# A change to a kernel

A Trainium2 kernel in raw Bass. Each change is traced through the code before it is run; then its result is given, and at the end why.

## The inputs

The reference program's inputs, by name, type and shape:

~~~text
x: float32 [8, 256, 256]
ctx_512: float32 [8, 120, 128]
L0_xattn_Wq: float32 [256, 256]
L0_xattn_bq: float32 [256]
L0_xattn_Wk: float32 [128, 256]
L0_xattn_bk: float32 [256]
L0_xattn_Wv: float32 [128, 256]
L0_xattn_bv: float32 [256]
L0_xattn_Wo: float32 [256, 256]
L0_xattn_bo: float32 [256]
L0_ffn_w_gate: float32 [1024, 256]
L0_ffn_w_up: float32 [1024, 256]
L0_ffn_w_down: float32 [256, 1024]
L1_xattn_ln1_g: float32 [256]
L1_xattn_ln1_b: float32 [256]
L1_xattn_ln2_g: float32 [256]
L1_xattn_ln2_b: float32 [256]
L1_xattn_a1_wq: float32 [16, 256, 32]
L1_xattn_a1_wk: float32 [16, 256, 32]
L1_xattn_a1_wv: float32 [16, 256, 32]
L1_xattn_a1_li1_w: float32 [512, 256]
L1_xattn_a1_li1_b: float32 [256]
L1_xattn_a1_lnx_g: float32 [256]
L1_xattn_a1_lnx_b: float32 [256]
L1_xattn_a1_lny_g: float32 [256]
L1_xattn_a1_lny_b: float32 [256]
L1_xattn_a1_ln3_g: float32 [256]
L1_xattn_a1_ln3_b: float32 [256]
L1_xattn_a1_li2_w: float32 [256, 1024]
L1_xattn_a1_li2_b: float32 [1024]
L1_xattn_a1_li3_w: float32 [1024, 256]
L1_xattn_a1_li3_b: float32 [256]
L1_xattn_a2_wq: float32 [16, 256, 32]
L1_xattn_a2_wk: float32 [16, 128, 32]
L1_xattn_a2_wv: float32 [16, 128, 32]
L1_xattn_a2_li1_w: float32 [512, 256]
L1_xattn_a2_li1_b: float32 [256]
L1_xattn_a2_lnx_g: float32 [256]
L1_xattn_a2_lnx_b: float32 [256]
L1_xattn_a2_lny_g: float32 [128]
L1_xattn_a2_lny_b: float32 [128]
L1_xattn_a2_ln3_g: float32 [256]
L1_xattn_a2_ln3_b: float32 [256]
L1_xattn_a2_li2_w: float32 [256, 1024]
L1_xattn_a2_li2_b: float32 [1024]
L1_xattn_a2_li3_w: float32 [1024, 256]
L1_xattn_a2_li3_b: float32 [256]
L1_ffn_W1: float32 [8, 256, 1024]
L1_ffn_W2: float32 [8, 1024, 256]
L1_ffn_Wg: float32 [256, 8]
L1_ffn_bg: float32 [8]
~~~

## The kernel

This version passes the check below. Parts that the changes do not touch are left out, as marked.

~~~python
from contextlib import ExitStack
import concourse.bass as bass
from concourse import mybir
F32 = mybir.dt.float32
BF16 = mybir.dt.bfloat16
F32R = mybir.dt.float32r
I32 = mybir.dt.int32
ALU = mybir.AluOpType
ACT = mybir.ActivationFunctionType
AX = mybir.AxisListType
P = 128
B, S, D = 8, 256, 256
C2, KV = 128, 120
# ... lines 14 to 16 left out
INNER = 1024
E = 8
T = S // P
KC = D // P
HC = INNER // P
TILES = B * T
TOKENS = B * S
NP = B // 2
PT_TILES = 2 * T
PS = 2 * S
PS_KV = 2 * KV
# ... lines 28 to 32 left out
L0_UNITS, A1_UNITS, A2_UNITS = 2 * B, 4 * B, 2 * B
TOTAL_AT, ROUND_AT = 4, (6, 9, 12)
FIRST = {"L0": 0, "a1": L0_UNITS, "a2": L0_UNITS + A1_UNITS}
COUNT = {"L0": L0_UNITS, "a1": A1_UNITS, "a2": A2_UNITS}
def build(nc, ins, out):
    ctx = ExitStack()
    with ctx:
# ... lines 40 to 45 left out
        ident = sb("ident", [P, P]); identb = sb("identb", [P, P], BF16)
# ... lines 47 to 73 left out
        r_a = layer("r_a", [P, 10432])
        PP = ["L0_xattn_bq", "L0_xattn_bk"]
        for a in ("a1", "a2"):
            PP += [f"L1_xattn_{a}_{n}" for n in ("lnx_g", "lnx_b", "lny_g", "lny_b", "ln3_g", "ln3_b", "li2_b")]
        col, ncol = {}, 0
# ... lines 79 to 82 left out
        BC = ["L0_xattn_bv", "L0_xattn_bo", "L1_xattn_ln1_g", "L1_xattn_ln1_b", "L1_xattn_ln2_g", "L1_xattn_ln2_b",
# ... lines 84 to 88 left out
        r_k = sb("r_k", [P, 8192], F32, arena_mem, "right")
# ... lines 90 to 93 left out
        def view(region, at, shape, dt=F32):
            n = 1
            for s in shape:
                n *= s
            v = region[:, at:at + (n if dt != BF16 else n // 2)]
            if dt != F32:
                v = v.bitcast(dt)
            if len(shape) == 2:
                v = v.rearrange("p (a b) -> p a b", a=shape[0])
            elif len(shape) == 3:
                v = v.rearrange("p (a b c) -> p a b c", a=shape[0], b=shape[1])
            elif len(shape) == 4:
                v = v.rearrange("p (a b c d) -> p a b c d", a=shape[0], b=shape[1], c=shape[2])
            return v
        def pv(n, m):
            return pvec[:, col[n][0] + m:col[n][0] + m + 1]
        def bv(n, tiles=PT_TILES):
            return bvec[:, BC.index(n):BC.index(n) + 1, :].to_broadcast([P, tiles, D])
        X = [x_all[:, PT_TILES * p:PT_TILES * (p + 1), :] for p in range(NP)]
        Y = [y_all[:, PT_TILES * p:PT_TILES * (p + 1), :] for p in range(NP)]
        QT0 = [view(r_v, 2048 * p, [KC, PS]) for p in range(NP)]
# ... lines 115 to 119 left out
        FTA = [view(r_a, 4096 + 1024 * k, [KC, PS]) for k in range(2)]
        pv_rows = view(r_a, 6144, [P])
        raw = [view(y_all[:].rearrange("p t n -> p (t n)"), 0, [2048]), view(y_all[:].rearrange("p t n -> p (t n)"), 2048, [2048]),
               view(r_k, 3840, [2048])]
        tern = [view(r_q, 4096 + 1024 * k, [2048], BF16) for k in range(3)]
        wgT, wuT = view(r_k, 6144, [KC, INNER], BF16), view(r_k, 7168, [KC, INNER], BF16)
# ... lines 126 to 132 stand in the diff
        OS = [view(r_a, 3328 + 1024 * k, [2, 2 * S]) for k in range(2)]
# ... lines 134 to 143 left out
        FTX, FTY = view(r_a, 8192, [KC, PS]), view(r_a, 9216, [KC, PS])
# ... lines 145 to 152 stand in the diff
        CT2 = view(r_a, 6400, [B, C2])
        CYT = view(r_a, 7424, [B * KV])
# ... lines 155 to 157 left out
        wq0, wk0, wv0 = view(r_w, 0, [KC, D]), view(r_w, 512, [D]), view(r_w, 768, [D])
        wo0 = view(r_w, 1024, [KC, D])
        W1 = {"wq": view(r_w, 1536, [KC, HD]), "wk": view(r_w, 2560, [KC, HD]), "wv": view(r_w, 3584, [KC, HD])}
# ... lines 161 to 166 stand in the diff
        AM2, SC2, SU2 = 456, 458, 460
        def sa(at, n, rows=P):
            return small[0:rows, at:at + n]
# ... lines 170 to 175 stand in the diff
                 "q_loaded0", "q_loaded1", "q_loaded2", "wo_loaded", "moe_loaded", "a1_loaded", "li_a1_loaded", "a2_loaded",
# ... lines 177 to 189 left out
        sem = {n: layer_sems.enter_context(nc.semaphore(n)) for n in NAMES}
        UNIT_OF, TOTAL = {}, L0_UNITS + A1_UNITS + A2_UNITS
# ... lines 192 to 229 left out
        with nc.Block() as block:
# ... lines 231 to 287 left out
                        sp.wait_ge(sem["xb_ready"], 2 * NP)
# ... lines 289 to 294 left out
            def _(pool):
                chain = norms = 0
                def link(ins_):
                    nonlocal chain
                    ins_.then_inc(sem["pool_chain"], 1)
                    chain += 1
                    pool.wait_ge(sem["pool_chain"], chain)
                def rstd(tiles=PT_TILES, twice=False):
                    nonlocal norms
                    at = LN_W * (norms % 4)
                    norms += 1
                    v = sa(at + 48, 2 * tiles).rearrange("p (t k) -> p t k", k=2)[:, :, 1]
                    ve = sa(at + 64, tiles)
                    pool.wait_ge(sem["var_ready"], norms)
                    if twice:
                        link(pool.tensor_tensor(ve, v, onepe[:, 0:tiles], ALU.mult))
                        link(pool.tensor_tensor(ve, ve, eps2[:, 0:tiles], ALU.add))
                    else:
                        link(pool.tensor_tensor(ve, v, epst[:, 0:tiles], ALU.add))
                    pool.tensor_tensor(sa(at + 72, tiles), ve, neghalf[:, 0:tiles], ALU.pow).then_inc(sem["rstd_ready"], 1)
# ... lines 315 to 354 left out
                def scaled(n, count):
                    pool.wait_ge(sem["rt_ready"], count)
                    dst, o, r = attended_rows(n)
                    pool.tensor_tensor(dst, o, r, ALU.mult).then_inc(sem["oT_ready"], 1)
                def past_maxima(a, i):
                    if i < COUNT[a]:
# ... lines 361 to 368 stand in the diff
                rstd()
                for p in range(NP + 1):
                    if p >= 1:
                        rstd(twice=True)
                        rstd()
# ... lines 374 to 387 left out
                for i in range(A1_UNITS):
                    causal(n0 + i, 0)
                    causal(n0 + i, 1)
                    if i % 2 == 1:
# ... lines 392 to 404 stand in the diff
                        y_plus(i)
                    if i >= 1:
                        rstd(twice=True)
                        rstd()
                for t in range(TILES):
                    scaled(FIRST["a2"] + t, L0_UNITS + t + 1)
                    pool.wait_ge(sem["xhq_ready"], t // PT_TILES + 1)
                    past_maxima("a2", t + 2)
                    add_li1(t, "a2")
                    pool.wait_ge(sem["y_li1_ready"], TILES + t + 1)
                    link(pool.tensor_tensor(x_all[:, t, :], x_all[:, t, :], y_all[:, t, :], ALU.add))
                    pool.tensor_tensor(x_all[:, t, :], x_all[:, t, :], bvec[:, BC.index("L1_xattn_a2_li3_b"), :], ALU.add
                                       ).then_inc(sem["x_pre_ready"], 1)
                for i in range(NP + 1):
                    if i < NP:
                        rstd()
# ... lines 421 to 427 stand in the diff
            def _(dve):
                chain = norms = 0
                def step(ins_):
                    nonlocal chain
                    ins_.then_inc(sem["dve_chain"], 1)
                    chain += 1
                    dve.wait_ge(sem["dve_chain"], chain)
                def stats(src, rows=P, tiles=PT_TILES):
                    nonlocal norms
                    k, at = norms, LN_W * (norms % 4)
                    norms += 1
                    for t in range(tiles):
                        ins_ = dve.bn_stats(sa(at + 6 * t, 6, rows), src[0:rows, t, :])
                    step(ins_)
                    for t in range(tiles):
                        ins_ = dve.bn_aggr(sa(at + 48 + 2 * t, 2, rows), sa(at + 6 * t, 6, rows))
                    ins_.then_inc(sem["var_ready"], 1)
                    return k
                def mean_of(k, t, rows=P):
                    return sa(LN_W * (k % 4) + 48 + 2 * t, 1, rows)
                def rstd_of(k, t, rows=P):
                    return sa(LN_W * (k % 4) + 72 + t, 1, rows)
                def apply(dst, src, k, rows=P, tiles=PT_TILES):
                    dve.wait_ge(sem["rstd_ready"], k + 1)
                    for t in range(tiles):
                        ins_ = dve.tensor_scalar(dst[0:rows, t, :], src[0:rows, t, :], mean_of(k, t, rows), rstd_of(k, t, rows),
                                                 ALU.subtract, ALU.mult)
                    return ins_
                def gained(tmp, dst, src, k, n):
                    g, b = (bvec[:, BC.index(f"L1_xattn_{n}_{e}"), :] for e in ("g", "b"))
                    dve.wait_ge(sem["var_ready"], k + 1)
# ... lines 459 to 461 left out
                    dve.wait_ge(sem["rstd_ready"], k + 1)
# ... lines 463 to 474 left out
                ins_.then_inc(sem["sel_ready"], 1)
                dve.wait_ge(sem["pv_ready"], 1)
# ... lines 477 to 498 left out
                    ins_.then_inc(sem["vm_ready"], 1)
# ... lines 500 to 517 left out
                    dve.wait_ge(sem["os_ready"], n + 1)
# ... lines 519 to 523 left out
                def spread_reciprocals(n):
# ... lines 525 to 530 left out
                    else:
                        if n >= 2:
                            dve.wait_ge(sem["oT_ready"], n - 1)
                        dve.transpose(RT[n % 2][:, 0:w], rec).then_inc(sem["rt_ready"], 1)
                def finish(n):
                    a = UNIT_OF[n][0]
                    if a == "a1":
                        dst, o, _ = attended_rows(n)
                        dve.tensor_tensor(dst, o, RT[0][:, 0:S], ALU.mult).then_inc(sem["oT_ready"], 1)
# ... lines 540 to 549 stand in the diff
                            dve.wait_ge(sem["wtot_done"], 1)
                            dve.tensor_scalar(mean_w[:], bank((TOTAL_AT + 1) % 2, 2)[:, S:S + 3], 1.0 / (INNER * D), EPS, ALU.mult, ALU.max
                                              ).then_inc(sem["wtot_used"], 1)
# ... lines 553 to 558 left out
                def rounding(i):
                    if i == 0:
                        dve.wait_ge(sem["bv_loaded"], 16 * (len(BC) - 1))
                        for n1, n3 in (("a1_li1_b", "a1_li3_b"), ("a2_li1_b", "a2_li3_b")):
                            n1, n3 = (bvec[:, BC.index("L1_xattn_" + n), :] for n in (n1, n3))
                            ins_ = dve.tensor_tensor(n3, n3, n1, ALU.subtract)
                        ins_.then_inc(sem["d_lid_ready"], 1)
                    if i in ROUND_AT:
# ... lines 567 to 573 stand in the diff
                    step(dve.reciprocal(sc, su))
                def attended_sum(p):
                    dve.wait_ge(sem["wo_done"], p + 1)
                    dve.wait_ge(sem["xbo_ready"], p + 1)
                    ins_ = dve.tensor_tensor(X[p].rearrange("p (k t) n -> p k (t n)", k=2), wo_banks(p),
                                             X[p].rearrange("p (k t) n -> p k (t n)", k=2), ALU.add)
                    ins_.then_inc(sem["wo_used"], 1)
                def front_stats(p):
                    dve.wait_ge(sem["wo_used"], p + 1)
                    return stats(X[p])
                def front_quant(p, k):
                    step(apply(XHB, X[p], k))
                    quant_scales(XHB, sa(AM, 4), sa(SU, 4), sa(SC, 4))
                    dve.tensor_scalar(sa(SGT + 4 * (p % 2), 4), sa(SU, 4), mean_w[:, 0:1], None, ALU.mult)
                    dve.tensor_scalar(sa(SUT + 4 * (p % 2), 4), sa(SU, 4), mean_w[:, 1:2], None, ALU.mult)
                    for t in range(PT_TILES):
                        ins_ = dve.tensor_scalar(XHB[:, t, :], XHB[:, t, :], sa(SC + t, 1), MAGIC, ALU.mult, ALU.add)
                    step(ins_)
                    dve.tensor_scalar(N1, XHB, -MAGIC, 127.0, ALU.add, ALU.min).then_inc(sem["n1_ready"], 1)
# ... lines 593 to 599 left out
                                                 ALU.mult, ALU.mult).then_inc(sem["hh_done"], 1)
                    dve.wait_ge(sem["hh_done"], 2 * g + 2)
# ... lines 602 to 611 left out
                def first_norm(p, k):
                    if p >= 1:
                        dve.wait_ge(sem["c_xT_done"], p)
                    gained(XHC, Y[p], X[p], k, "ln1")
# ... lines 616 to 625 stand in the diff
                    gated(p, 0)
# ... lines 627 to 643 left out
                down_sum(NP - 1, 3)
# ... lines 645 to 670 stand in the diff
                        dve.wait_ge(sem["dn_done"], p + 1)
                        dve.wait_ge(sem["yb_ready"], p + 1)
                        flat = "p (k t) n -> p k (t n)"
# ... lines 674 to 678 left out
                            dve.wait_ge(sem["xqT_done"], p)
# ... lines 680 to 686 stand in the diff
                    mx, idx = (sa(at, PT_TILES).rearrange("p (t o) -> p t o", o=1).to_broadcast([P, PT_TILES, E]) for at in (LMX, IDX))
# ... lines 688 to 695 left out
                    step(dve.tensor_reduce(sa(IDX, PT_TILES), lg, AX.X, ALU.min))
# ... lines 697 to 703 stand in the diff
                        dve.wait_ge(sem["dn_done"], NP + p + 1)
                        dve.wait_ge(sem["yb_ready"], NP + p + 1)
                        flat = "p (k t) n -> p k (t n)"
# ... lines 707 to 717 left out
            def _(act):
                def table(f):
                    act.activation(touched[:], neghalf[:, 0:1], f)
                act.wait_ge(sem["pvT_done"], 1)
                act.activation(pvec[:], ps[:, 7, 0:ncol], ACT.Copy).then_inc(sem["pv_ready"], 1)
                for p in range(NP):
# ... lines 724 to 726 left out
                    act.activation(FTA[p % 2], ps[:, 0:2, :], ACT.Copy).then_inc(sem["ft_ready"], 1)
# ... lines 728 to 730 left out
                    for m in range(2):
                        for par in range(2):
                            k = 2 * m + par
                            ins_ = act.activation(KM0[:, k, 2 * p:2 * p + 2, :],
# ... lines 735 to 743 stand in the diff
                    act.activation(maxT[:], bank((n + 1) % 2, 2)[:, 0:S], ACT.Copy).then_inc(sem["maxT_ready"], 1)
# ... lines 745 to 755 left out
                        act.wait_ge(sem["oT_ready"], n - 1)
                    act.activation(OS[n % 2][:, :, 0:w], bank(n % 2, 0, 2)[:, :, 0:w], ACT.Copy).then_inc(sem["os_ready"], 1)
                def attention(a, between):
                    for i in range(COUNT[a] + 1):
                        if i < COUNT[a]:
                            max_copy(FIRST[a] + i)
                        if i >= 1:
                            out_copy(FIRST[a] + i - 1)
                        if i < COUNT[a]:
                            exponentials(FIRST[a] + i)
                        between(i)
                def ternary(i):
# ... lines 768 to 770 left out
                    if i + 1 in ROUND_AT:
                        k = ROUND_AT.index(i + 1)
                        act.wait_ge(sem["scale_ready"], 1)
                        act.activation(raw[k], raw[k], ACT.Identity, bias=magic[:], scale=scale_w[:, k:k + 1]).then_inc(sem["scaled"], 1)
                    if i - 1 in ROUND_AT:
                        k = ROUND_AT.index(i - 1)
                        act.wait_ge(sem["rounded"], k + 1)
                        act.activation(tern[k], raw[k], ACT.Identity, bias=neg_magic[:], scale=1.0).then_inc(sem["tern_ready"], 1)
                attention("L0", ternary)
                table(ACT.Silu)
# ... lines 781 to 790 stand in the diff
                    act.activation(N1T, ps[:, 3 if p == 0 else 5, :].bitcast(BF16).rearrange("p (c s) -> p c s", c=KC), ACT.Copy
# ... lines 792 to 797 left out
                            act.wait_ge(sem["hh_done"], 2 * g + j - 1)
# ... lines 799 to 825 left out
                            act.activation(dst, ps[:, 6 + (12 * p + k) % 2, :], ACT.Copy).then_inc(sem["c_ready"], 1)
# ... lines 827 to 861 left out
                def piece_ready():
                    nonlocal pieces
                    pieces += 1
                    act.wait_ge(sem["r_done"], pieces)
                    return ps[:, 4 + (pieces - 1) % 2, :]
                def ff_inputs(p, at, a):
                    act.wait_ge(sem["x3T_done"], at + p + 1)
                    gained_copy(FT3, ps[:, 2:4, :], f"L1_xattn_{a}_ln3_g", f"L1_xattn_{a}_ln3_b").then_inc(sem["ft3_ready"], 1)
                def hidden(a):
                    for m in range(HC):
                        src = piece_ready()
                        act.activation(HT[:, m, :], src, ACT.Gelu, bias=pv(f"L1_xattn_{a}_li2_b", m), scale=1.0
                                       ).then_inc(sem["r_ready"], 1)
                for p in range(NP):
# ... lines 876 to 890 stand in the diff
                    if i >= 2:
                        act.wait_ge(sem["xqT_done"], i - 1)
# ... lines 893 to 902 stand in the diff
                for i in range(1, NP + 2):
                    if i <= NP:
                        ff_inputs(i - 1, NP, "a2")
                    if i >= 2:
                        act.wait_ge(sem["xqT_done"], NP + i - 1)
                        act.activation(FTQ, ps[:, 2:4, :], ACT.Copy).then_inc(sem["ftq_ready"], 1)
# ... lines 909 to 911 left out
            def _(pe):
                pe.wait_ge(sem["const_ready"], 2)
                def transpose_rows(o, src):
                    for m in range(KC):
                        for t in range(PT_TILES):
                            ins_ = pe.transpose(o[:, m, t * P:(t + 1) * P], src[:, t, m * P:(m + 1) * P], ident[:])
                    return ins_
                def ctx_transposes(p):
                    if p == 0:
                        pe.wait_ge(sem["ctx_loaded"], 16)
                    if p >= 1:
                        pe.wait_ge(sem["ctxT_ready"], p)
                    for b in range(2):
                        ins_ = pe.transpose(ps[:, 4, KV * b:KV * (b + 1)], CT[0:KV, 2 * p + b, :], ident[0:KV, 0:KV])
                    ins_.then_inc(sem["ctxT_done"], 1)
# ... lines 927 to 931 left out
                        pe.wait_ge(sem["km_ready"], p)
                        pe.wait_ge(sem["vm_ready"], p)
# ... lines 934 to 939 left out
                def x_transposes(p):
                    pe.wait_ge(sem["xh_ready"], p + 1)
                    if p >= 1:
                        pe.wait_ge(sem["ft_ready"], p)
                    transpose_rows(ps[:, 0:2, :], XHA[p % 2]).then_inc(sem["xT_done"], 1)
                def first_queries(p):
# ... lines 946 to 963 stand in the diff
                        pe.wait_ge(sem["os_ready"], n - 1)
# ... lines 965 to 1016 left out
                                          start=(a == "a2" or x == 0), stop=(a == "a2" or x == 1), tile_position=(0, 32 * j))
                def weighted(n):
# ... lines 1019 to 1028 left out
                    else:
                        for x in range(2):
                            at = S * x if a == "a2" else 0
                            for j in range(4):
# ... lines 1033 to 1045 stand in the diff
                        if n < n1:
# ... lines 1047 to 1058 stand in the diff
                            ins_ = pe.matmul(o[:, t // 2, (t % 2) * D:(t % 2 + 1) * D], src[:, c, t * P:(t + 1) * P], w[:, c, :],
# ... lines 1060 to 1073 stand in the diff
                            ins_ = pe.transpose(o[:, m * PS + t * P:m * PS + (t + 1) * P], N1[:, t, m * P:(m + 1) * P], identb[:])
# ... lines 1075 to 1081 left out
                            pe.wait_ge(sem["hh_done"], 2 * g + j - 1)
# ... lines 1083 to 1091 left out
                        pe.wait_ge(sem["wo_used"], NP)
# ... lines 1093 to 1100 left out
                def down(p, i):
# ... lines 1102 to 1105 left out
                    for c in range(HC):
# ... lines 1107 to 1133 stand in the diff
                    if p >= 1:
                        pe.wait_ge(sem["c_ready"], 12 * p)
# ... lines 1136 to 1145 left out
                                pe.wait_ge(sem["c_ready"], n - 1)
# ... lines 1147 to 1182 left out
                    project(p - 1, 4, HEAD)
# ... lines 1184 to 1192 stand in the diff
                    if pieces >= 2:
                        pe.wait_ge(sem["r_ready"], pieces - 1)
                    pieces += 1
                    return ps[:, 4 + (pieces - 1) % 2, :]
                def attended(p, a):
                    at = 0 if a == "a1" else NP
                    per = COUNT[a] // NP
                    if at + p >= 1 and not (a == "a2" and p == 1):
# ... lines 1201 to 1209 stand in the diff
                        o = piece()
# ... lines 1211 to 1213 left out
                def ff_down(p, a):
                    if p >= 1:
                        pe.wait_ge(sem["y_ready" if a == "a1" else "x5_ready"], p)
                    elif a == "a2":
# ... lines 1218 to 1228 stand in the diff
                    for b in range(2):
# ... lines 1230 to 1252 stand in the diff
                        pe.wait_ge(sem["xhq_ready"], i - 1)
                        pe.wait_ge(sem["ft3_ready"], min(i, NP))
                        transpose_rows(ps[:, 2:4, :], XHQ).then_inc(sem["xqT_done"], 1)
                    if i <= NP:
                        up(i - 1, "a1")
# ... lines 1258 to 1285 stand in the diff
                        pe.wait_ge(sem["xhq_ready"], NP + i - 1)
# ... lines 1287 to 1403 left out
                def step(ins_):
                    ins_.then_inc(es["route_chain"], 1)
                    n[0] += 1
                    dve.wait_ge(es["route_chain"], n[0])
# ... lines 1408 to 1517 left out
~~~

## The check

Each version is built for the chip and then run in the instruction-level simulator with its race detector on. The run must end, and the outputs must be finite and agree with the reference within bounds. A version can fail by a data race, a semaphore race, a deadlock, NaN or inf, wrong values, a read of memory that it has not written, or a refusal by the build. The simulator fills memory that was never written with NaN and refuses most reads of bytes that still belong to an earlier tile.

## Change 1, to the kernel above

~~~diff
--- before.py
+++ after.py
@@ -126,7 +126,8 @@
         wdT = view(r_v, 7168, [HC, D], BF16)
         HEAD = 5
         def wo_banks(p):
-            return ps[:, 6:8, :] if p == 2 else ps[:, 4:6, :]
+            return ps[:, 0:2, :] if p < 2 else ps[:, 6:8, :] if p == 2 else ps[:, 4:6, :]
+        TERN_BANK = (2, 6, 4)
         PT = view(r_a, 0, [4, 2 * S])
         PM = view(r_a, 2048, [4, 2, P])
         MX = max_rows[:]
@@ -145,8 +146,9 @@
         QT = [view(r_q, 2048 * p, [4, PS]) for p in range(NP)]
         KT = [view(r_k, 2048 * p, [4, PS]) for p in range(NP)]
         V1 = [view(r_v, 2048 * p, [PT_TILES, HD]) for p in range(NP)]
-        XB = [view(r_a, 1024 * k, [PT_TILES, D]) for k in range(2)]
-        XH3 = view(r_a, 2048, [PT_TILES, D])
+        XB = {"a1": [view(r_k, 4096 + 1024 * k, [PT_TILES, D]) for k in range(2)],
+              "a2": [view(r_a, 6400 + 1024 * k, [PT_TILES, D]) for k in range(2)]}
+        XH3 = {"a1": view(r_k, 6144, [PT_TILES, D]), "a2": view(r_a, 8448, [PT_TILES, D])}
         XHQ = view(r_a, 3072, [PT_TILES, D])
         FT3 = view(r_a, 4096, [KC, PS])
         FTQ = view(r_a, 5120, [KC, PS])
@@ -161,6 +163,7 @@
         W2 = {"wq": view(r_a, 8384, [KC, HD]), "wk": view(r_a, 9408, [1, HD]), "wv": view(r_a, 9920, [1, HD])}
         LI = {"a1": dict(li1=view(r_w, 0, [4, D]), li2=view(r_w, 1024, [KC, INNER]), li3=view(r_w, 3072, [HC, D])),
               "a2": dict(li1=view(r_w, 0, [4, D]), li2=view(r_w, 1024, [KC, INNER]), li3=view(r_w, 3072, [HC, D]))}
+        CTX_STATS, CTX_APPLY = (16, 17, 18, 19), (21, 22, 23, 24)
         LN_W = 80
         NMX, RS, AM, SC, SU, SGT, SUT, SD = 320, 336, 352, 356, 360, 364, 372, 380
         LG, EQ, LMX, IDX = 384, 416, 448, 452
@@ -170,6 +173,8 @@
         ps = ctx.enter_context(nc.psum_tensor("ps", [P, 8, 512], F32))
         def li1_banks(p, a):
             return ps[:, 6:8, :] if a == "a2" and p == 1 else ps[:, 0:2, :]
+        def q0_bank(p, m):
+            return 2 + m if p + 1 < NP else (4, 7)[m]
         def bank(h, b, n=1):
             return ps[:, 4 * h + b, :] if n == 1 else ps[:, 4 * h + b:4 * h + b + n, :]
         NAMES = ["x_loaded0", "x_loaded1", "x_loaded2", "x_loaded3", "ctx_loaded", "w0_loaded", "pv_loaded", "bv0_loaded", "bv_loaded",
@@ -361,8 +366,8 @@
                         pool.wait_ge(sem["max_ready"], FIRST[a] + i + 1)
                 for i in range(L0_UNITS):
                     scaled(i, i + 1)
-                    if i % 4 == 3:
-                        p = i // 4
+                    if i in (3, 7, 11, 13):
+                        p = (3, 7, 11, 13).index(i)
                         pool.wait_ge(sem["xh_ready"], p + 1)
                         past_maxima("L0", i + 2)
                         pool.tensor_tensor(X[p], X[p], bv("L0_xattn_bo"), ALU.add).then_inc(sem["xbo_ready"], 1)
@@ -392,13 +397,14 @@
                         pool.wait_ge(sem["c_xh_ready"], i // 8 + 1)
                         past_maxima("a1", i + 1)
                         add_li1(i // 2, "a1")
+                    if i == CTX_STATS[-1] + 1:
+                        rstd(B)
                 def y_plus(p):
                     pool.wait_ge(sem["xb_ready"], p + 1)
                     pool.wait_ge(sem["xh3_ready"], p + 1)
-                    link(pool.tensor_tensor(Y[p], Y[p], XB[p % 2], ALU.add))
+                    link(pool.tensor_tensor(Y[p], Y[p], XB["a1"][p % 2], ALU.add))
                     pool.tensor_tensor(Y[p], Y[p], bv("L1_xattn_a1_li3_b"), ALU.add).then_inc(sem["yb_ready"], 1)
                 pool.wait_ge(sem["d_lid_ready"], 1)
-                rstd(B)
                 for i in range(NP + 1):
                     if i < NP:
                         rstd()
@@ -421,7 +427,7 @@
                         pool.wait_ge(sem["xb_ready"], NP + i + 1)
                         pool.wait_ge(sem["xh3_ready"], NP + i + 1)
                         pool.wait_ge(sem["x_pre_ready"], PT_TILES * (i + 1))
-                        pool.tensor_tensor(X[i], X[i], XB[i % 2], ALU.add).then_inc(sem["yb_ready"], 1)
+                        pool.tensor_tensor(X[i], X[i], XB["a2"][i % 2], ALU.add).then_inc(sem["yb_ready"], 1)
                     if i >= 1:
                         rstd()
             @block.vector
@@ -540,10 +546,12 @@
                     if a == "a2":
                         spread_reciprocals(n)
                         dve.wait_ge(sem["rt_ready"], L0_UNITS + n - FIRST["a2"] + 1)
-                def attention(a, between):
+                def attention(a, between, following):
                     for i in range(COUNT[a] + 2):
                         if i < COUNT[a]:
                             maxima(FIRST[a] + i)
+                        if i == COUNT[a]:
+                            following()
                         if i >= 2:
                             finish(FIRST[a] + i - 2)
                         if FIRST[a] + i == TOTAL_AT:
@@ -567,7 +575,6 @@
                         k = ROUND_AT.index(i)
                         dve.wait_ge(sem["scaled"], k + 1)
                         dve.tensor_scalar(raw[k], raw[k], MAGIC + 1.0, MAGIC - 1.0, ALU.min, ALU.max).then_inc(sem["rounded"], 1)
-                attention("L0", rounding)
                 def quant_scales(src, am, su, sc):
                     step(dve.tensor_reduce(am, src, AX.X, ALU.max, apply_absolute_value=True))
                     step(dve.tensor_scalar(su, am, EPS, 1.0 / 127.0, ALU.max, ALU.mult))
@@ -616,10 +623,14 @@
                     return stats(Y[p])
                 def second_norm(p, k):
                     apply(XHC, Y[p], k).then_inc(sem["c_xh_ready"], 1)
-                attended_sum(0)
-                kb = front_stats(0)
+                def front_first():
+                    nonlocal kb
+                    attended_sum(0)
+                    kb = front_stats(0)
+                kb = None
+                attention("L0", rounding, front_first)
+                front_quant(0, kb)
                 attended_sum(1)
-                front_quant(0, kb)
                 attended_sum(2)
                 attended_sum(3)
                 for p in range(NP):
@@ -645,26 +656,47 @@
                 kx = output_stats(NP - 1)
                 ky = first_norm(NP - 1, kx)
                 second_norm(NP - 1, ky)
-                attention("a1", lambda i: None)
                 def normed_sum(i, at):
                     dve.wait_ge(sem["li1_done"], at + i + 1)
                     dve.wait_ge(sem["y_li1_ready"], PT_TILES * (at + i + 1))
                     if at + i >= 2:
                         dve.wait_ge(sem["yb_ready"], at + i - 1)
+                    a = "a1" if at == 0 else "a2"
                     flat = "p (k t) n -> p k (t n)"
-                    ins_ = dve.tensor_tensor(XB[i % 2].rearrange(flat, k=2), li1_banks(i, "a1" if at == 0 else "a2"),
+                    ins_ = dve.tensor_tensor(XB[a][i % 2].rearrange(flat, k=2), li1_banks(i, a),
                                              Y[i].rearrange(flat, k=2), ALU.add)
                     ins_.then_inc(sem["xb_ready"], 1)
                     dve.wait_ge(sem["xb_ready"], at + i + 1)
-                    k = stats(XB[i % 2])
+                    k = stats(XB[a][i % 2])
                     if at + i >= 1:
                         dve.wait_ge(sem["x3T_done"], at + i)
-                    apply(XH3, XB[i % 2], k).then_inc(sem["xh3_ready"], 1)
-                dve.wait_ge(sem["ctx2_loaded"], 16)
-                kc = stats(CT2, KV, B)
-                apply(CT2, CT2, kc, KV, B).then_inc(sem["cxh_ready"], 1)
+                    apply(XH3[a], XB[a][i % 2], k).then_inc(sem["xh3_ready"], 1)
+                def context(i):
+                    nonlocal norms, kc
+                    if i in CTX_STATS:
+                        k = CTX_STATS.index(i)
+                        if k == 0:
+                            dve.wait_ge(sem["ctx2_loaded"], 16)
+                            kc, norms = norms, norms + 1
+                        at = LN_W * (kc % 4)
+                        for t in (2 * k, 2 * k + 1):
+                            ins_ = dve.bn_stats(sa(at + 6 * t, 6, KV), CT2[0:KV, t, :])
+                        step(ins_)
+                        for t in (2 * k, 2 * k + 1):
+                            ins_ = dve.bn_aggr(sa(at + 48 + 2 * t, 2, KV), sa(at + 6 * t, 6, KV))
+                        if i == CTX_STATS[-1]:
+                            ins_.then_inc(sem["var_ready"], 1)
+                    if i in CTX_APPLY:
+                        k = CTX_APPLY.index(i)
+                        dve.wait_ge(sem["rstd_ready"], kc + 1)
+                        for t in (2 * k, 2 * k + 1):
+                            ins_ = dve.tensor_scalar(CT2[0:KV, t, :], CT2[0:KV, t, :], mean_of(kc, t, KV), rstd_of(kc, t, KV),
+                                                     ALU.subtract, ALU.mult)
+                        ins_.then_inc(sem["cxh_ready"], 1)
+                kc = None
+                attention("a1", context, lambda: normed_sum(0, 0))
                 for i in range(NP + 1):
-                    if i < NP:
+                    if 1 <= i < NP:
                         normed_sum(i, 0)
                     if i >= 1:
                         p = i - 1
@@ -680,7 +712,7 @@
                         gained(XHQ, Y[p], Y[p], k, "ln2")
                         k = stats(Y[p])
                         apply(XHQ, Y[p], k).then_inc(sem["xhq_ready"], 1)
-                attention("a2", lambda i: None)
+                attention("a2", lambda i: None, lambda: normed_sum(0, NP))
                 def choose(p):
                     dve.wait_ge(sem["logits_done"], p + 1)
                     lg, eq = (sa(at, PT_TILES * E).rearrange("p (t e) -> p t e", t=PT_TILES) for at in (LG, EQ))
@@ -697,7 +729,7 @@
                     dve.tensor_tensor(onehot[:, PT_TILES * p:PT_TILES * (p + 1), :], eb, idx, ALU.is_equal)
                 dve.wait_ge(sem["moe_loaded"], 32)
                 for i in range(NP + 2):
-                    if i < NP:
+                    if 1 <= i < NP:
                         normed_sum(i, NP)
                     if 1 <= i <= NP:
                         p = i - 1
@@ -735,9 +767,9 @@
                                                   ps[:, 5, PS_KV * m:PS_KV * (m + 1)].rearrange("p (b k) -> p b k", b=2),
                                                   ACT.Identity, bias=bk_mask[:, k:k + 1], scale=par_mask[:, par:par + 1])
                     ins_.then_inc(sem["km_ready"], 1)
-                    act.wait_ge(sem["q0_done"], p + 1)
                     for m in range(KC):
-                        ins_ = act.activation(QT0[p][:, m, :], ps[:, 2 + m, :], ACT.Identity, bias=pv("L0_xattn_bq", m), scale=1.0)
+                        act.wait_ge(sem["q0_done"], KC * p + m + 1)
+                        ins_ = act.activation(QT0[p][:, m, :], ps[:, q0_bank(p, m), :], ACT.Identity, bias=pv("L0_xattn_bq", m), scale=1.0)
                     ins_.then_inc(sem["q0_ready"], 1)
                 def max_copy(n):
                     act.wait_ge(sem["maxT_done"], n + 1)
@@ -781,10 +813,10 @@
                 for k, dst in ((0, wgT), (1, wuT)):
                     act.wait_ge(sem["ternT_done"], k + 1)
                     for i in range(KC):
-                        act.activation(dst[:, i, :], ps[:, 2 * k + i, :].bitcast(BF16), ACT.Copy).then_inc(sem["ternT_ready"], 1)
+                        act.activation(dst[:, i, :], ps[:, TERN_BANK[k] + i, :].bitcast(BF16), ACT.Copy).then_inc(sem["ternT_ready"], 1)
                 act.wait_ge(sem["ternT_done"], 3)
                 for c in range(KC):
-                    act.activation(wdT[:, :, c * P:(c + 1) * P], ps[:, 6 + c, :].bitcast(BF16).rearrange("p (i o) -> p i o", i=HC),
+                    act.activation(wdT[:, :, c * P:(c + 1) * P], ps[:, TERN_BANK[2] + c, :].bitcast(BF16).rearrange("p (i o) -> p i o", i=HC),
                                    ACT.Copy).then_inc(sem["ternT_ready"], 1)
                 def input_copy(p):
                     act.wait_ge(sem["n1T_done"], p + 1)
@@ -876,15 +908,19 @@
                     act.wait_ge(sem["cyT_done"], p + 1)
                     act.activation(CYT[:, PS_KV * p:PS_KV * (p + 1)], ps[:, 2 + p % 2, 0:PS_KV], ACT.Identity,
                                    bias=pv("L1_xattn_a2_lny_b", 0), scale=pv("L1_xattn_a2_lny_g", 0)).then_inc(sem["cyT_ready"], 1)
-                for p in range(NP):
+                def keys_copies(p):
                     for h in range(2):
                         src = piece_ready()
                         act.activation(KT2[p][:, 2 * h:2 * h + 2, :, :],
                                        src[:, 0:2 * PS_KV].rearrange("p (m b k) -> p m b k", m=2, b=2), ACT.Copy
                                        ).then_inc(sem["r_ready"], 1)
+                def values_copies(p):
                     for b in range(2):
                         src = piece_ready()
                         act.activation(V2[2 * p + b][0:KV, :], src[0:KV, :], ACT.Copy).then_inc(sem["r_ready"], 1)
+                for p in range(2):
+                    keys_copies(p)
+                    values_copies(p)
                 for i in range(1, NP + 2):
                     if i <= NP:
                         ff_inputs(i - 1, 0, "a1")
@@ -893,10 +929,16 @@
                         gained_copy(FTQ, ps[:, 2:4, :], "L1_xattn_a2_lnx_g", "L1_xattn_a2_lnx_b").then_inc(sem["ftq_ready"], 1)
                     if i <= NP:
                         hidden("a1")
+                    if i == NP + 1:
+                        values_copies(3)
                     if i >= 2:
                         for m in range(4):
                             src = piece_ready()
                             act.activation(QT[i - 2][:, m, :], src, ACT.Copy).then_inc(sem["r_ready"], 1)
+                    if i == NP:
+                        keys_copies(2)
+                        values_copies(2)
+                        keys_copies(3)
                 table(ACT.Exp)
                 attention("a2", lambda i: None)
                 table(ACT.Gelu)
@@ -946,18 +988,13 @@
                     pe.wait_ge(sem["ft_ready"], p + 1)
                     if p >= 1:
                         pe.wait_ge(sem["q0_ready"], p)
+                    if p == NP - 1:
+                        pe.wait_ge(sem["pv_ready"], 1)
                     for m in range(KC):
                         for c in range(KC):
-                            ins_ = pe.matmul(ps[:, 2 + m, :], wq0[:, c, m * P:(m + 1) * P], FTA[p % 2][:, c, :],
+                            ins_ = pe.matmul(ps[:, q0_bank(p, m), :], wq0[:, c, m * P:(m + 1) * P], FTA[p % 2][:, c, :],
                                              start=(c == 0), stop=(c == KC - 1))
-                    ins_.then_inc(sem["q0_done"], 1)
-                pe.wait_ge(sem["pv_loaded"], 16 * len(PP))
-                pe.transpose(ps[:, 7, 0:ncol], pv_rows[0:ncol, :], ident[0:ncol, 0:ncol]).then_inc(sem["pvT_done"], 1)
-                for p in range(NP):
-                    ctx_transposes(p)
-                    x_transposes(p)
-                    keys_values(p)
-                    first_queries(p)
+                        ins_.then_inc(sem["q0_done"], 1)
                 def scores(n):
                     a, b, m = UNIT_OF[n]
                     if n >= 2:
@@ -1033,13 +1070,18 @@
                                 ins_ = pe.matmul(o[32 * j:32 * j + 32, at:at + S], values(n, j, x), weights_of(n, j, x),
                                                  start=(a == "a2" or x == 0), stop=(a == "a2" or x == 1), tile_position=(0, 32 * j))
                     ins_.then_inc(sem["pv_done"], 1)
-                def attention(a):
+                def attention(a, banks_free, following):
                     n0, n1 = FIRST[a], FIRST[a] + COUNT[a]
                     for n in range(n0, n1 + 1):
                         if n == TOTAL_AT + 1:
                             pe.wait_ge(sem["wtot_used"], 1)
-                        if n < n1:
+                        if n == n0 + 1:
+                            banks_free()
+                        if n0 < n < n1:
                             scores(n)
+                        if n == n1:
+                            pe.wait_ge(sem["os_ready"], n1 - 1)
+                            following()
                         if n > n0:
                             sums(n - 1)
                             weighted(n - 1)
@@ -1047,12 +1089,6 @@
                             max_transposes(n)
                             key_scores(n)
                             shifts(n)
-                pe.wait_ge(sem["q0_ready"], NP)
-                pe.wait_ge(sem["km_ready"], NP)
-                pe.wait_ge(sem["vm_ready"], NP)
-                pe.wait_ge(sem["pv_ready"], 1)
-                pe.wait_ge(sem["sel_ready"], 1)
-                attention("L0")
                 def project_rows(o, src, w, chunks):
                     for t in range(PT_TILES):
                         for c in range(chunks):
@@ -1060,14 +1096,20 @@
                                              start=(c == 0), stop=(c == chunks - 1))
                     return ins_
                 def output(p):
-                    if p in (1, 3):
-                        pe.wait_ge(sem["wo_used"], (p + 1) // 2)
+                    if p == 0:
+                        pe.wait_ge(sem["wo_loaded"], 16)
+                    elif p == 1:
+                        pe.wait_ge(sem["wo_used"], 1)
+                    else:
+                        pe.wait_ge(sem["ternT_ready"], 2 * p)
                     pe.wait_ge(sem["oT_ready"], 4 * p + 4)
                     project_rows(wo_banks(p), QT0[p], wo0, KC).then_inc(sem["wo_done"], 1)
                 def input_transposes(p):
                     pe.wait_ge(sem["n1_ready"], p + 1)
                     if p >= 1:
                         pe.wait_ge(sem["n2T_ready"], PT_TILES * p - 1)
+                    else:
+                        pe.wait_ge(sem["ternT_ready"], 2)
                     o = ps[:, 3 if p == 0 else 5, :].bitcast(BF16)
                     for m in range(KC):
                         for t in range(PT_TILES):
@@ -1107,27 +1149,40 @@
                         ins_ = pe.matmul(ps[:, 4, (i % 2) * D:(i % 2 + 1) * D], N2T[g % 2][:, c, :], wdT[:, c, :],
                                          start=(c == 0), stop=(c == HC - 1))
                     ins_.then_inc(sem["dn0_done"], 1)
-                pe.wait_ge(sem["wo_loaded"], 16)
-                pe.wait_ge(sem["os_ready"], L0_UNITS)
-                output(0)
-                for k in range(2):
+                def ternary_transposes(k):
                     pe.wait_ge(sem["tern_ready"], k + 1)
-                    t_k = tern[k].rearrange("p (c i) -> p c i", i=D)
+                    w = tern[k].rearrange("p (c i) -> p c i", i=D if k < 2 else INNER)
                     for i in range(KC):
                         for c in range(HC):
-                            ins_ = pe.transpose(ps[:, 2 * k + i, c * 64:(c + 1) * 64].bitcast(BF16), t_k[:, c, i * P:(i + 1) * P], identb[:])
+                            o = ps[:, TERN_BANK[k] + i, c * 64:(c + 1) * 64].bitcast(BF16)
+                            ins_ = pe.transpose(o, w[:, c, i * P:(i + 1) * P] if k < 2 else w[:, i, c * P:(c + 1) * P], identb[:])
                     ins_.then_inc(sem["ternT_done"], 1)
-                pe.wait_ge(sem["tern_ready"], 3)
-                t_d = tern[2].rearrange("p (c i) -> p c i", i=INNER)
-                for c in range(KC):
-                    for i in range(HC):
-                        ins_ = pe.transpose(ps[:, 6 + c, i * 64:(i + 1) * 64].bitcast(BF16), t_d[:, c, i * P:(i + 1) * P], identb[:])
-                ins_.then_inc(sem["ternT_done"], 1)
+                pe.wait_ge(sem["pv_loaded"], 16 * len(PP))
+                pe.transpose(ps[:, 7, 0:ncol], pv_rows[0:ncol, :], ident[0:ncol, 0:ncol]).then_inc(sem["pvT_done"], 1)
+                for p in range(NP):
+                    ctx_transposes(p)
+                    x_transposes(p)
+                    keys_values(p)
+                    if p == NP - 1:
+                        pe.wait_ge(sem["q0_ready"], NP - 1)
+                        pe.wait_ge(sem["ft_ready"], NP)
+                        scores(0)
+                    first_queries(p)
+                def first_banks_free():
+                    pe.wait_ge(sem["q0_ready"], NP)
+                    pe.wait_ge(sem["km_ready"], NP)
+                pe.wait_ge(sem["vm_ready"], NP)
+                pe.wait_ge(sem["sel_ready"], 1)
+                attention("L0", first_banks_free, lambda: output(0))
+                ternary_transposes(0)
                 output(1)
-                pe.wait_ge(sem["ternT_ready"], 6)
+                ternary_transposes(1)
+                pe.wait_ge(sem["os_ready"], L0_UNITS)
+                ternary_transposes(2)
                 output(2)
                 input_transposes(0)
                 output(3)
+                pe.wait_ge(sem["wo_used"], 2)
                 gate_up(0, 0)
                 def a1_transposes(p):
                     pe.wait_ge(sem["c_xh_ready"], p + 1)
@@ -1184,9 +1239,13 @@
                 down(NP - 1, 3)
                 project(NP - 2, HEAD, 12)
                 a1_transposes(NP - 1)
-                project(NP - 1, 0, 12)
-                pe.wait_ge(sem["c_ready"], 12 * NP)
-                attention("a1")
+                project(NP - 1, 0, 8)
+                pe.wait_ge(sem["hh_done"], 2 * TILES)
+                scores(FIRST["a1"])
+                project(NP - 1, 8, 12)
+                pe.wait_ge(sem["c_ready"], 12 * NP - 1)
+                def values_copied():
+                    pe.wait_ge(sem["c_ready"], 12 * NP)
                 pieces = 0
                 def piece():
                     nonlocal pieces
@@ -1201,9 +1260,9 @@
                         pe.wait_ge(sem["xb_ready"], at + p)
                     pe.wait_ge(sem["oT_ready"], FIRST[a] + per * (p + 1))
                     project_rows(li1_banks(p, a), QT[p], LI[a]["li1"], HD // P).then_inc(sem["li1_done"], 1)
-                def ff_transposes(p, at):
-                    pe.wait_ge(sem["xh3_ready"], at + p + 1)
-                    transpose_rows(ps[:, 2:4, :], XH3).then_inc(sem["x3T_done"], 1)
+                def ff_transposes(p, a):
+                    pe.wait_ge(sem["xh3_ready"], (0 if a == "a1" else NP) + p + 1)
+                    transpose_rows(ps[:, 2:4, :], XH3[a]).then_inc(sem["x3T_done"], 1)
                 def up(p, a):
                     pe.wait_ge(sem["ft3_ready"], (0 if a == "a1" else NP) + p + 1)
                     for m in range(HC):
@@ -1218,11 +1277,12 @@
                         pe.wait_ge(sem["xb_ready"], NP + 2)
                     pe.wait_ge(sem["r_ready"], hidden_at[a, p])
                     project_rows(ps[:, 6:8, :], HT, LI[a]["li3"], HC).then_inc(sem["dn_done"], 1)
+                def first_attended(a):
+                    pe.wait_ge(sem[f"li_{a}_loaded"], 48)
+                    attended(0, a)
                 hidden_at = {}
-                pe.wait_ge(sem["li_a1_loaded"], 48)
-                pe.wait_ge(sem["os_ready"], L0_UNITS + A1_UNITS)
-                attended(0, "a1")
-                pe.wait_ge(sem["cxh_ready"], 1)
+                attention("a1", values_copied, lambda: first_attended("a1"))
+                pe.wait_ge(sem["cxh_ready"], NP)
                 for p in range(NP):
                     if p >= 2:
                         pe.wait_ge(sem["cyT_ready"], p - 1)
@@ -1230,23 +1290,26 @@
                         ins_ = pe.transpose(ps[:, 2 + p % 2, KV * b:KV * (b + 1)], CT2[0:KV, 2 * p + b, :], ident[0:KV, 0:KV])
                     ins_.then_inc(sem["cyT_done"], 1)
                 pe.wait_ge(sem["a2_loaded"], 16 * 4)
-                for p in range(NP):
+                def context_keys(p):
                     pe.wait_ge(sem["cyT_ready"], p + 1)
-                    c = CYT[:, PS_KV * p:PS_KV * (p + 1)]
                     for h in range(2):
                         o = piece()
                         for m in range(2):
-                            ins_ = pe.matmul(o[:, PS_KV * m:PS_KV * (m + 1)], W2["wk"][:, 0, (2 * h + m) * P:(2 * h + m + 1) * P], c,
-                                             start=True, stop=True)
+                            ins_ = pe.matmul(o[:, PS_KV * m:PS_KV * (m + 1)], W2["wk"][:, 0, (2 * h + m) * P:(2 * h + m + 1) * P],
+                                             CYT[:, PS_KV * p:PS_KV * (p + 1)], start=True, stop=True)
                         ins_.then_inc(sem["r_done"], 1)
-                    for b in range(2):
+                def context_values(p):
+                    for b in (2 * p, 2 * p + 1):
                         o = piece()
-                        pe.matmul(o[0:KV, :], c[:, KV * b:KV * (b + 1)], W2["wv"][:, 0, :], start=True, stop=True
+                        pe.matmul(o[0:KV, :], CYT[:, KV * b:KV * (b + 1)], W2["wv"][:, 0, :], start=True, stop=True
                                   ).then_inc(sem["r_done"], 1)
+                for p in range(2):
+                    context_keys(p)
+                    context_values(p)
                 pe.wait_ge(sem["cyT_ready"], NP)
                 for i in range(1, NP + 2):
                     if i <= NP:
-                        ff_transposes(i - 1, 0)
+                        ff_transposes(i - 1, "a1")
                     if i < NP:
                         attended(i, "a1")
                     if i >= 2:
@@ -1258,28 +1321,37 @@
                         hidden_at["a1", i - 1] = pieces
                         if i == NP:
                             ff_down(i - 1, "a1")
+                    if i == NP + 1:
+                        context_values(3)
                     if i >= 2:
                         pe.wait_ge(sem["ftq_ready"], i - 1)
+                        if i == NP + 1:
+                            pe.wait_ge(sem["xb_ready"], NP)
+                            pe.wait_ge(sem["r_ready"], pieces)
+                            scores(FIRST["a2"])
                         for m in range(4):
                             o = piece()
                             for c in range(KC):
                                 ins_ = pe.matmul(o, W2["wq"][:, c, m * P:(m + 1) * P], FTQ[:, c, :], start=(c == 0), stop=(c == KC - 1))
                             ins_.then_inc(sem["r_done"], 1)
+                    if i == NP:
+                        context_keys(2)
+                        context_values(2)
+                        context_keys(3)
                     if i < NP:
                         ff_down(i - 1, "a1")
-                pe.wait_ge(sem["r_ready"], pieces)
+                last_query = pieces
+                def queries_copied():
+                    pe.wait_ge(sem["r_ready"], last_query)
                 pe.wait_ge(sem["y_ready"], NP)
-                attention("a2")
-                pe.wait_ge(sem["li_a2_loaded"], 48)
-                pe.wait_ge(sem["os_ready"], L0_UNITS + A1_UNITS + A2_UNITS)
+                attention("a2", queries_copied, lambda: first_attended("a2"))
                 pe.wait_ge(sem["moe_loaded"], 32)
-                attended(0, "a2")
                 attended(1, "a2")
                 for i in range(1, NP + 2):
                     if i <= NP:
                         if i >= 3:
                             pe.wait_ge(sem["lg_ready"], i - 2)
-                        ff_transposes(i - 1, NP)
+                        ff_transposes(i - 1, "a2")
                     if 2 <= i < NP:
                         attended(i, "a2")
                     if i >= 2:
~~~

### Trace

1. Hunks in order.
- `wo_banks`, `TERN_BANK`: output projection banks 0:2 for p<2; ternary transposes in banks 2/3, 6/7, 4/5.
- `XB`, `XH3` become dicts: a1 in r_k 4096..7168, a2 in r_a 6400..9472.
- `CTX_STATS`, `CTX_APPLY`, `q0_bank`: context norm spread over a1 trips; last q0 goes to banks 4 and 7.
- Pool: bias add for p=3 at i=13; `rstd(B)` moves to i=20 of the a1 loop; new XB names.
- DVE: `attention` gains `following`, called at `i == COUNT[a]` before `finish`; L0 passes `front_first`, a1 `normed_sum(0, 0)`, a2 `normed_sum(0, NP)`; `context` added; later loops start at 1.
- ACT: q0_done counted per m; TERN_BANK; keys and values copies reordered.
- PE: `scores` of each phase's first unit issued early, `banks_free` and `following` hooks, `output`, ternary, `context_keys`, `context_values` moved.

2. q0_done. PE increments once per m; ACT waits `KC * p + m + 1`: 1,2 for p=0, 7,8 for p=3. Eight increments, eight waits. Bank 4 at p=3 last held context transposes and bank 7 the pvec transpose; `pe.wait_ge(sem["pv_ready"], 1)` covers bank 7. The wait for the bank 4 copy lies in `keys_values`, left out. KM0 and QT0 of batch 0 are ready at `scores(0)` through q0_ready 3, and banks 0:2 through ft_ready 4.

3. L0 start. At n=0 `max_transposes(0)` writes bank 6 (`bank((n + 1) % 2, 2)`), freed by vm_ready NP. At n=1 `first_banks_free` waits q0_ready 4 and km_ready 4 before `scores(1)` enters banks 4 up. Closed for the printed banks.

4. L0 end. At n=16 PE waits os_ready 15, so unit 14's banks 0:1 are copied, then `output(0)` writes them while unit 15 runs in half 1. DVE at i=16 runs `attended_sum(0)` and `front_stats(0)`: waits are wo_done 1 and xbo_ready 1 (Pool, i=3). Could this hang, since `finish(14)` and `finish(15)` are still to come? `stats` only increments var_ready; the rstd_ready wait sits in `front_quant(0, kb)`, placed after `attention`. Pool reaches `rstd()` after `scaled(15)`, which `spread_reciprocals(15)` feeds. No cycle here.

5. Context norm. DVE i=16 takes `kc = norms`; tiles 0,1 then; i=19 tiles 6,7 and var_ready. Pool's `rstd(B)` at i=20 uses the matching norm number; DVE's wait at i=21 needs Pool trip 20, which needs exponentials of unit 20, not DVE trip 21. PE waits cxh_ready 4, with four increments. The ctx2 load's own waits on the SP queue are left out.

6. a1 following. At DVE i=32, `normed_sum(0, 0)` waits li1_done 1. PE `attended(0, "a1")` waits oT_ready 16+8=24 and os_ready 47; both come from earlier trips. XB writes r_k 4096..5120 (KT[2], units over by then), XH3 writes 6144..7168 (KT[3]); PE issued key_scores of the last unit before li1, and matmuls complete in order. `apply` then waits rstd_ready. Pool's route to that rstd is its a1 loop up to i=31: `causal`, `add_li1`, and `past_maxima("a1", 32)`, which is skipped. Unit 31's exponentials come after ACT's `out_copy` of local unit 30 (n=46), whose wait is oT_ready 45, given by local unit 28, finished at DVE i=30. In a1 the scaling is DVE's own (`dve.tensor_tensor(dst, o, RT[0]...)`), so Pool waits for nothing from `finish(30)`. It proceeds.

7. a2 following. The same call is now made with at=NP, at DVE i=16. Does Pool's route to this rstd also avoid `finish(14)`? The DVE order at i=16 is no maxima, `following()`, then `finish(FIRST[a] + 14)`. `normed_sum(0, NP)` waits, among others:
- li1_done 5: PE `first_attended("a2")`, oT_ready 48+4=52, available.
- y_li1_ready 20: Pool t=3, available.
- then `stats` increments var_ready, and `apply(XH3[a], ...)` begins with `dve.wait_ge(sem["rstd_ready"], k + 1)`.

8. Who increments rstd_ready for that k. Pool's preceding post-a1 loop gives 4 single rstd and 4 pairs, matched by DVE's four a1 sums and the two norms per p (output and ln2). The next rstd stands in `for i in range(NP + 1): if i < NP: rstd()`, after `for t in range(TILES)`. That t loop starts each trip with `scaled(FIRST["a2"] + t, L0_UNITS + t + 1)`, i.e. `pool.wait_ge(sem["rt_ready"], count)`.
 - t=0 needs 17; DVE `finish` of local 0 at i=2 gives it.
 - t=13 needs 30; `finish` of local 13 at i=15 gives it.
 - t=14 needs 31; `finish` of local 14 stands at i=16 behind `following()`.

9. Could rt_ready reach 31 otherwise? The increment is `dve.transpose(RT[n % 2]...).then_inc(sem["rt_ready"], 1)` in `spread_reciprocals`, and for a2 it is called in `finish`: `if a == "a2": spread_reciprocals(n)`, with the DVE's own wait `L0_UNITS + n - FIRST["a2"] + 1` confirming the count of 16+14+1=31 at local 14. After local 13 the value is 30. Pool's queue is in order, so no rstd passes the blocked `scaled`. DVE waits for Pool's rstd; Pool waits for DVE's transpose. The cycle closes on every schedule. In the old code all `finish` calls came before `normed_sum(0, NP)`.

10. Remaining places, briefly. Piece order on PE and ACT agrees: keys and values 0,1; then up and queries; at i=4 keys2, values2, keys3; at i=5 values3 before the queries. r_a 6400..9472 for a2 overlaps CT2, CYT and W2, all consumed by PE before li1_done 5. The KT2, V2 and HT views are left out, so overlap with r_k 4096 up cannot be judged. `scores(FIRST["a1"])` follows hh_done 32, and c_ready 47 frees bank 6; bank 7 is released by `values_copied`.

11. Weighing: no earlier race or bad read is shown by the printed lines, though several hidden views leave a small risk. The a2 wait cycle between DVE `apply` (rstd_ready) and Pool `scaled` (rt_ready 31) is certain. The forecast is that the run stops in a2's attention with Vector and Pool waiting on each other.

Verdict before the run: it deadlocks (chance of passing: 3 in 100).

### Result

The version failed with a data race.

~~~text
RaceCondition: Single-core race (core 0)
WRITE(r_a) without proper synchronization with prior op READ(r_a) which is DVE instruction #759, but this WRITE is only synchronized with DVE instructions through #754.
Prior Instruction I-2151 : DVE TensorTensor wait:S[dve_chain]>=322 out=[dt.float32@r_q_set+7936:[[8192, 128], [1, 256]]] in=[dt.float32@r_a_set+4352:[[10432, 128], [1, 256]], dt.float32@r_a_set+5888:[[10432, 128], [1, 256]]] op=AluOpType.mult  update:S[oT_ready]++1
Current Instruction I-3642 : ACT Activation wait:S[x3T_done]>=1 out=[dt.float32@r_a_set+4096:[[10432, 128], [1, 512]]] in=[dt.float32@ps_set+1024:[[4096, 128], [1, 512]], dt.float32@pvec_set+14:[[42, 128], [1, 1]], dt.float32@pvec_set+12:[[42, 128], [1, 1]], 0] func=ActivationFunctionType.Identity 
~~~

## Trying a fix

The write is ACT's `FT3` copy in `ff_inputs(0, 0, "a1")`, at 4096..5120. The read is DVE #759, `finish(47)`: `OS[1]` at 4352, `RT[0]` at 5888. `normed_sum(0, 0)` now precedes `finish(46)` and `finish(47)`, so x3T_done 1 orders ACT only behind `apply`, #754. The `lambda: normed_sum(0, 0)` hook set this off. ACT must wait for the phase's last oT_ready, 48; that keeps the early sum, and a2 gets 64 likewise. The a2 hook has a worse form: DVE awaits rstd_ready before `finish(62)`, while Pool needs rt_ready 31 from that call before its rstd. With Pool's order kept, that sum's wait for rstd_ready must follow the finishes. DVE also awaits Pool's last scaling.

~~~diff
--- before.py
+++ after.py
@@ -713,5 +713,7 @@
                         k = stats(Y[p])
                         apply(XHQ, Y[p], k).then_inc(sem["xhq_ready"], 1)
-                attention("a2", lambda i: None, lambda: normed_sum(0, NP))
+                attention("a2", lambda i: None, lambda: None)
+                dve.wait_ge(sem["oT_ready"], FIRST["a2"] + COUNT["a2"])
+                normed_sum(0, NP)
                 def choose(p):
                     dve.wait_ge(sem["logits_done"], p + 1)
@@ -898,4 +900,6 @@
                     return ps[:, 4 + (pieces - 1) % 2, :]
                 def ff_inputs(p, at, a):
+                    if p == 0:
+                        act.wait_ge(sem["oT_ready"], FIRST[a] + COUNT[a])
                     act.wait_ge(sem["x3T_done"], at + p + 1)
                     gained_copy(FT3, ps[:, 2:4, :], f"L1_xattn_{a}_ln3_g", f"L1_xattn_{a}_ln3_b").then_inc(sem["ft3_ready"], 1)
~~~

oT_ready 48 follows `finish(47)`, which needs nothing of ACT later than `out_copy(47)`, so the wait closes the race without a cycle. Pool's a2 increments come after that wait. In a2 every `finish` now precedes the rstd wait, and Pool can reach 64 unaided. The main risk is a fault hidden behind the first: left-out views, or a2's early PE hook with its load. Those unseen lines are why passing is likely but not certain. Chance of passing: 69 in 100.

The patched version passed the check.

The pass confirms that ordering ACT behind oT_ready 48 clears the race; the patched version was not run on a chip. It adds more order than needed: `normed_sum(0, NP)` leaves the a2 hook, giving up that overlap, and ACT's wait for 64 repeats what x3T_done 5 already carries from DVE's wait for 64. An earlier Pool `rstd()`, placed after the trip of local unit 13, could break the cycle with the hook kept. No run tested DVE's wait for 64 alone.

## Why change 1 failed

The deciding rule comes from the message and from the Trainium skill's architecture page: engines are ordered only by semaphores, and unsynced access to the same memory is a real hazard. Before the change every `finish` preceded `normed_sum(0, 0)` on DVE, so xh3_ready, and through it `x3T_done`, covered the last read of `OS`. A chip could scale overwritten data; no run on a chip shows whether it does.

The trace in hindsight. Step 6 fell short. It checked XB, XH3 and the Pool wait, and ended "It proceeds", which is true of the waits only. It never asked what the early xh3_ready releases. The chain to `gained_copy(FT3, ...)` is printed, and so are the views of FT3 and `OS`. Step 10 then spoke of overlaps without this pair, and step 11's statement that the printed lines show no earlier race was false.

The cycle of steps 7 to 9 recounts correctly. It was not run, since the race stopped the simulator in the earlier phase. So step 11's forecast of a stop in a2's attention, and the verdict of a deadlock, named the wrong failure. The patched version lacks the cycle: the first a2 sum stands after `attention("a2", ...)`, so every a2 `finish` comes before DVE waits for that rstd.

To carry over. When a producer is hoisted above the last consumers on its own engine, follow its semaphore to every later writer on other engines, and compare those buffers' offsets with what the overtaken instructions still read. Finding a later deadlock does not close the phases before it.
